# A change to a kernel

A Trainium2 kernel in raw Bass. Each change is traced through the code before it is run; then its result is given, and at the end why.

## The inputs

The reference program's inputs, by name, type and shape:

~~~text
x: float32 [16, 128, 256]
ctx_2048: float32 [16, 128, 256]
itok_BxS_0_1023: int32 [16, 128]
L0_attn_W_qkv: float32 [768, 256]
L0_attn_W_o: float32 [256, 256]
L0_xattn_W_kvc: float32 [256, 64]
L0_xattn_W_dq: float32 [256, 96]
L0_xattn_W_uq: float32 [96, 2048]
L0_xattn_W_qr: float32 [96, 1024]
L0_xattn_W_uk: float32 [64, 2048]
L0_xattn_W_kr: float32 [64, 64]
L0_xattn_W_uv: float32 [64, 2048]
L0_xattn_W_o: float32 [2048, 256]
L0_ffn_gate_w: float32 [16, 256]
L0_ffn_w_gate: float32 [16, 256, 176]
L0_ffn_w_up: float32 [16, 256, 176]
L0_ffn_w_down: float32 [16, 176, 256]
L0_ffn_sw_gate: float32 [256, 352]
L0_ffn_sw_up: float32 [256, 352]
L0_ffn_sw_down: float32 [352, 256]
~~~

## The kernel

This version passes the check below. Parts that the changes do not touch are left out, as marked.

~~~python
from contextlib import ExitStack
import numpy as np
import concourse.bass as bass
from concourse import mybir
ALU = mybir.AluOpType
ACT = mybir.ActivationFunctionType
AX = mybir.AxisListType
F32 = mybir.dt.float32
BF16 = mybir.dt.bfloat16
I32 = mybir.dt.int32
U32 = mybir.dt.uint32
P = 128
TILES, CM = 16, 256
CC = CM // P
H, HD = 16, 16
# ... lines 16 to 18 left out
LOOKBACK = 8
NEG = -1e30
# ... lines 21 to 24 left out
NTOK = TILES * P
SCALE_A = HD ** -0.5
SCALE_B = float(np.float32(1.0) / np.sqrt(XHD + R).astype(np.float32))
# ... lines 28 to 31 left out
def layer(nc, io, y_out):
    ctx = ExitStack()
    with ctx:
# ... lines 35 to 45 left out
        key_pos = sb("key_pos", [P, P])
# ... lines 47 to 83 left out
        seg = sb("seg", [P, 1], I32)
        seg_f = sb("seg_f", [P, 1])
        mask_d = sb("mask_d", [P, P])
        mask_b = sb("mask_b", [P, P])
# ... lines 88 to 108 left out
        x2 = sb("x2", [P, CM])
# ... lines 110 to 170 left out
        const_in = sem("const_in")
# ... lines 172 to 182 left out
        xT_in, x_in_s, ctxT_in, seg_in = sem("xT_in"), sem("x_in_s"), sem("ctxT_in"), sem("seg_in")
        (chain_a_rope, chain_a_att, chain_a_norm, chain_b_latent, chain_b_mask, chain_b_max, chain_b_att,
         chain_b_norm, chain_c_top, chain_c_choose, chain_c_slot, chain_c_mid, chain_d_mid, chain_e_norm) = (
            sem(f"chain_{n}") for n in ("a_rope", "a_att", "a_norm", "b_latent", "b_mask", "b_max", "b_att",
                                        "b_norm", "c_top", "c_choose", "c_slot", "c_mid", "d_mid", "e_norm"))
# ... lines 188 to 222 left out
        b_mask = sem("b_mask")
        b_score_psum = sem("b_score_psum")
        b_score = sem("b_score")
# ... lines 226 to 234 left out
        b_rstd = sem("b_rstd")
        b_x2 = sem("b_x2")
        c_row = sem("c_row")
# ... lines 238 to 254 left out
        y_out_s = sem("y_out_s")
# ... lines 256 to 266 left out
        def at(eng, s, value):
            if not isinstance(value, int) or value > 0:
                eng.wait_ge(s, value)
        def link(eng, s, base):
            n = [0]
            def f(ins):
                n[0] += 1
                ins.then_inc(s, 1)
                eng.wait_ge(s, base + n[0])
            return f
        def two_ago(e, i, back):
            if isinstance(i, int):
                return e - 1
            return e - 1 if back <= 2 else e
        def alone(eng):
            eng.sem_inc(waited, 1)
# ... lines 283 to 295 stand in the diff
            with eng.Fori(1, E // D_RING) as i:
                for k in range(D_RING):
                    step(i, k)
            for k in range(3):
                step(E // D_RING, k)
        def have(i, k, n):
            if isinstance(i, int):
                return 0 <= D_RING * i + k - n < E
            return True
        block = ctx.enter_context(nc.Block())
        @block.sync
        def _(eng):
# ... lines 308 to 338 left out
            def load_expert(i, k):
                e = D_RING * i + k
                at(eng, d_gu_psum, e - D_RING + 1 if not isinstance(i, int) or i else 0)
                eng.dma_start(ew[:, k, :, :], io["ew"][bass.ds(e, 1), :, :].rearrange(
                    "e (c p) n -> p (e c) n", p=P)).then_inc(ew_in[k], 16)
            def load_slots(i, k):
                e = D_RING * i + k
                at(eng, d_copied, e - D_RING + 1 if not isinstance(i, int) or i else 0)
                at(eng, d_xT_psum, e - D_RING + 1 if not isinstance(i, int) or i else 0)
                eng.dma_start(ex[:, k, :], slots_dram[bass.ds(e * CAP, CAP), :]).then_inc(ex_in[k], 16)
            for k in range(D_RING):
                load_expert(0, k)
            def store_shared(t):
# ... lines 352 to 358 stand in the diff
                if b is not None:
# ... lines 360 to 376 stand in the diff
            with eng.Fori(1, E // D_RING) as i:
                for k in range(D_RING):
                    load_slots(i, k)
                    load_expert(i, k)
            for n in range(2):
                eng.wait_ge(d_added[n], 16 * E // 2)
            tokens = "(g p j) c -> g p (j c)"
            ov = y_out.rearrange("b s c -> (b s) c").rearrange(tokens, p=P, j=4)
            for g in range(4):
# ... lines 386 to 393 left out
        def _(eng):
# ... lines 395 to 407 left out
            def a_turn(t):
                if isinstance(t, int) and t == 0:
                    eng.wait_ge(const_in, 16 * 10)
# ... lines 411 to 439 left out
            def a_turn_out(t):
                eng.wait_ge(a_att, t + 1)
                for c in range(CC):
                    mm = turn(SA[3][:, P * c:P * c + P], att_a[:, P * c:P * c + P])
                mm.then_inc(a_attT_psum, 1)
            def a_out(t):
                if isinstance(t, int) and t == 0:
# ... lines 447 to 451 left out
            def b_input(t):
                if isinstance(t, int) and t == 0:
# ... lines 454 to 488 left out
            def b_scores(t, g):
                if g % 2 == 0:
                    eng.wait_ge(b_rope, 4 * t + 2 + g)
                    eng.wait_ge(b_nope, 2 * t + 1 + g // 2)
                if g < 2:
                    eng.wait_ge(b_rot, 4 * t + 3 + g)
                elif g == 3:
                    eng.wait_ge(b_score, 4 * t + 1)
                for j in range(4):
                    h = 4 * g + j
                    qq, kk = (qq_e, kk_e) if h % 2 == 0 else (qq_o, kk_o)
                    mm = eng.matmul(SB[(1 + g) % 3][:, P * j:P * j + P], qq[:, h // 2, :], kk[:, :],
                                    start=True, stop=True)
                mm.then_inc(b_score_psum, 1)
            def b_turn(t, g):
                eng.wait_ge(b_weights, 4 * t + g + 1)
                eng.wait_ge(b_score, 4 * t + min(g + 2, 4))
                if g == 3:
                    eng.wait_ge(b_pT, 4 * t + 1)
                for j in range(4):
                    mm = turn(SB[(2 + g) % 3][:, P * j:P * j + P], prob_b[:, 4 * g + j, :])
                mm.then_inc(b_pT_psum, 1)
# ... lines 511 to 517 left out
            def b_out(t, half):
                eng.wait_ge(b_attT, 2 * t + half + 1)
                for j in range(4 * half, 4 * half + 4):
                    mm = eng.matmul(SB[0][:, 0:CM], att_bT[:, j, :], wvo[:, j, :],
                                    start=j == 0, stop=j == H // 2 - 1)
                if half == 1:
                    mm.then_inc(b_wo, 1)
            def c_turn(t):
                eng.wait_ge(b_x2, t + 1)
                at(eng, c_y, t)
                for c in range(CC):
                    mm = turn(SC[:, P * c:P * c + P], x2[:, P * c:P * c + P])
                mm.then_inc(c_xT_psum, 1)
            def c_router(t):
                eng.wait_ge(c_xT, t + 1)
                for c in range(CC):
                    mm = eng.matmul(SC[:, 0:E], x2T[:, c, :], wgate[:, c, :], start=c == 0, stop=c == CC - 1)
                mm.then_inc(c_logit_psum, 1)
            def c_up(t, half):
                if half == 0:
                    eng.wait_ge(c_slot, t + 1)
                else:
                    eng.wait_ge(c_mid, 2 * t + 1)
                for c in range(CC):
                    mm = eng.matmul(SC[:, 0:2 * SH], x2T[:, c, :], wsh[:, c, 2 * SH * half:2 * SH * (half + 1)],
                                    start=c == 0, stop=c == CC - 1)
                mm.then_inc(c_gu_psum, 1)
            def c_ranks(t):
                eng.wait_ge(c_chosen, t + 1)
                eng.wait_ge(c_logit, t + 1)
                eng.matmul(SC[:, 0:E], earlier[:, :], chosen_bf[:, :], start=True, stop=False)
                eng.matmul(SC[:, 0:E], ones_bf[:, :], seen_bf[:, :], start=False, stop=True).then_inc(c_rank, 1)
            def c_turn_mid(t):
                eng.wait_ge(c_mid, 2 * t + 2)
                for c in range(3):
                    n = min(P, SI - P * c)
                    mm = turn(SC[0:n, P * c:P * c + P], sh_mid[:, P * c:P * c + n])
                mm.then_inc(c_midT_psum, 1)
            def c_out(t):
                eng.wait_ge(c_midT, t + 1)
                for c in range(3):
                    n = min(P, SI - P * c)
                    mm = eng.matmul(SC[:, 0:CM], sh_midT[0:n, c, :], wshd[0:n, c, :], start=c == 0, stop=c == 2)
                mm.then_inc(c_down, 1)
# ... lines 562 to 567 left out
                        mm.then_inc(wqk_psum, 1)
            def multiply_wvo():
                eng.wait_ge(wvo_in, 16 * 4)
                for h in range(H):
                    j, odd = h // 2, h % 2
                    if h in (8, 12):
                        eng.wait_ge(wqk_sb, h // 4 - 1)
                    wox = wox_lo[:, h, :] if h < 8 else wox_hi[(h - 8) // 4][:, h % 4, :]
                    mm = eng.matmul(bank[(6, 7, 4, 5)[j // 2]][KVC * odd:KVC * odd + KVC, CM * (j % 2):CM * (j % 2) + CM],
# ... lines 577 to 639 stand in the diff
                    b_out(b, 0)
                if a is not None:
# ... lines 642 to 649 stand in the diff
                if have(i, k, 0):
                    e = D_RING * i + k
                    eng.wait_ge(ex_in[k], 16 * (i + 1))
                    at(eng, d_xT, two_ago(e, i, 0))
                    for c in range(CC):
                        mm = turn(bank[k % 2][:, P * c:P * c + P], ex[:, k, P * c:P * c + P])
                    mm.then_inc(d_xT_psum, 1)
                if have(i, k, 1):
                    e, s = D_RING * i + k - 1, (k - 1) % D_RING
# ... lines 659 to 682 left out
            eng.wait_ge(c_y, TILES)
            run_experts(expert, eng)
        @block.scalar
        def _(eng):
# ... lines 687 to 706 left out
            def a_exps(t):
                eng.wait_ge(a_score, 4 * t + 4)
                at(eng, a_av, t)
                for j in range(4):
                    eng.activation(prob_a[:, 4 * j:4 * j + 4, :], SA[j][:, :].rearrange("p (g q) -> p g q", q=P),
                                   ACT.Exp, scale=SCALE_A).then_inc(a_exp, 1)
# ... lines 713 to 737 left out
            def b_exps(t, g):
                eng.wait_ge(b_score, 4 * t + g + 1)
# ... lines 740 to 745 left out
            def b_prob_copy(t, g):
                eng.wait_ge(b_pT_psum, 4 * t + g + 1)
                at(eng, b_av, 2 * t)
                eng.activation(prob_bT[:, 4 * g:4 * g + 4, :], SB[(2 + g) % 3][:, :].rearrange(
                    "p (j q) -> p j q", q=P), ACT.Copy).then_inc(b_pT, 1)
# ... lines 751 to 755 left out
            def c_input_copy(t):
                eng.wait_ge(b_x2, t + 1)
                at(eng, c_sent, 16 * TOPK * t)
                at(eng, y_out_s, 32 * t)
                eng.activation(row[:, 0:CM], x2[:, :], ACT.Copy).then_inc(c_row, 1)
                eng.wait_ge(c_xT_psum, t + 1)
                at(eng, c_gu_psum, 2 * t)
                eng.activation(x2T[:, :, :], SC[:, 0:CM].rearrange("p (c q) -> p c q", q=P),
                               ACT.Copy).then_inc(c_xT, 1)
            def c_router_exp(t):
                eng.wait_ge(c_logit, t + 1)
                eng.wait_ge(c_top, t + 1)
                eng.activation(gexp[:, :], logit[:, :], ACT.Exp, bias=neg_top[:, :],
                               accum_out=gsum[:, :]).then_inc(c_gexp, 1)
            def c_gate_exp(t, half):
                eng.wait_ge(c_gu_psum, 2 * t + half + 1)
                at(eng, c_mid, 2 * t)
                eng.activation(sh_exp[:, half, :], SC[:, 0:SH], ACT.Tanh, scale=0.5).then_inc(c_gexp2, 1)
            def c_mid_copy(t):
                eng.wait_ge(c_midT_psum, t + 1)
                at(eng, c_down, t)
                eng.activation(sh_midT[:, 0:2, :], SC[:, 0:2 * P].rearrange("p (c q) -> p c q", q=P), ACT.Copy)
                eng.activation(sh_midT[0:SI - 2 * P, 2, :], SC[0:SI - 2 * P, 2 * P:3 * P],
                               ACT.Copy).then_inc(c_midT, 1)
# ... lines 780 to 782 left out
                    eng.activation(wqk[:, 512 * b:512 * b + 512], bank[4 + b][0:QC, :], ACT.Copy).then_inc(wqk_sb, 1)
            def copy_wvo():
                for n, b in enumerate((6, 7, 4, 5)):
                    eng.wait_ge(wvo_psum, n + 1)
                    eng.activation(wvo[:, 2 * n:2 * n + 2, :], bank[b][:, :].rearrange("p (j o) -> p j o", o=CM),
                                   ACT.Copy).then_inc(wvo_sb, 1)
            for dst, name in ((cos_a, "cos_a"), (sin_a, "sin_a"), (ident, "ident"), (cos_b, "cos_b"),
                              (sin_b, "sin_b"), (key_pos, "key_pos"), (slot_base, "slot_base"),
                              (expert_no, "expert_no"), (earlier, "earlier")):
# ... lines 792 to 846 stand in the diff
                if not isinstance(i, int) or i:
                    eng.wait_ge(d_down, e - D_RING + 1)
                eng.dma_start(ewd[:, k, :, :], io["ewd"][bass.ds(e, 1), :, :].rearrange(
                    "e (c p) n -> p (e c) n", c=2)).then_inc(ewd_in[k], 16)
            def expert(i, k):
                if have(i, k, 0):
                    load_down(i, k)
                    e = D_RING * i + k
                    eng.wait_ge(d_xT_psum, e + 1)
# ... lines 856 to 879 left out
        def _(eng):
            def a_rope(t):
                eng.wait_ge(a_qk_psum, t + 1)
                then = link(eng, chain_a_rope, 3 * t)
                pairs = "p (i two) -> p i two"
                eng.tensor_tensor(qk_cos[:, :], SA[0][:, :], cos_a[:, :], ALU.mult)
# ... lines 886 to 888 left out
                eng.tensor_tensor(dst[:, :, 0:1], src[:, :, 1:2], tab[:, :, 0:1], ALU.mult)
                then(eng.tensor_tensor(dst[:, :, 1:2], src[:, :, 0:1], tab[:, :, 1:2], ALU.mult))
                then(eng.tensor_tensor(qk_rot[:, :], qk_cos[:, :], qk_sin[:, :], ALU.add))
                then(eng.tensor_tensor(qk_sq[:, :], qk_rot[:, :], qk_rot[:, :], ALU.mult))
                at(eng, a_rs, t)
                eng.tensor_reduce(qk_ss[:, :], qk_sq[:, :].rearrange("p (i d) -> p i d", d=HD), AX.X, ALU.add)\
                   .then_inc(a_ss, 1)
            def a_scale(t):
                eng.wait_ge(a_rs, t + 1)
                at(eng, a_tr, 2 * t)
                eng.tensor_tensor(qk_pad[:, :, 0:HD], qk_rot[:, :].rearrange("p (i d) -> p i d", d=HD),
                                  qk_rs[:, :, None].to_broadcast([P, 2 * H, HD]), ALU.mult).then_inc(a_qk, 1)
            def a_normalise(t):
                eng.wait_ge(a_raw_turned, t + 1)
                then = link(eng, chain_a_att, t)
# ... lines 904 to 906 left out
                eng.tensor_tensor(att_a[:, :].rearrange("p (h d) -> p h d", d=HD), heads[:, :, 0:HD],
                                  rec_a[:, :, None].to_broadcast([P, H, HD]), ALU.mult).then_inc(a_att, 1)
            def norm(which, res, out, then, var_s, rstd_s, t, done_s):
                then(eng.bn_stats(stats[which][:, :], res[:, :]))
                alone(eng)
                eng.bn_aggr(mv[which][:, :], stats[which][:, :]).then_inc(var_s, 1)
                eng.wait_ge(rstd_s, t + 1)
                eng.tensor_scalar(out[:, :], res[:, :], mv[which][:, 0:1], rstd[which][:, :],
                                  ALU.subtract, ALU.mult).then_inc(done_s, 1)
            def a_residual(t):
                eng.wait_ge(a_wo, t + 1)
                eng.wait_ge(x_in_s, 16 * (t + 1))
                eng.tensor_tensor(res_a[:, :], SA[1][:, 0:CM], x_in[:, :], ALU.add).then_inc(a_res, 1)
# ... lines 920 to 922 left out
                norm("a", res_a, x1, link(eng, chain_a_norm, t), a_var, a_rstd, t, a_x1)
            def b_rotate_keys(t):
                eng.wait_ge(b_qc, t + 1)
                at(eng, b_score_psum, 4 * t)
                then = link(eng, chain_b_latent, t)
                eng.tensor_tensor(kr_cos[:, :], SB[0][:, P:2 * P], cos_b[:, :], ALU.mult)
                then(eng.tensor_tensor(kr_sin[:, :], SB[0][:, 2 * P:3 * P], sin_b[:, :], ALU.mult))
                eng.tensor_tensor(kk_e[R:2 * R, :], kr_cos[R:2 * R, :], kr_sin[R:2 * R, :], ALU.add)
                eng.tensor_tensor(kk_o[0:R, :], kr_cos[0:R, :], kr_sin[0:R, :], ALU.add).then_inc(b_keys, 1)
            def b_rotate(t, half):
                at(eng, b_rope, 4 * t)
                for use, dst, tab, bk in ((0, qr_cos, cos_b, SB[1]), (1, qr_sin, sin_b, SB[2])):
                    eng.wait_ge(b_q_psum, 6 * t + 3 * half + use + 1)
                    eng.tensor_tensor(dst[:, half, :].rearrange("p (j q) -> p j q", q=P),
                                      bk[:, :].rearrange("p (j q) -> p j q", q=P),
                                      tab[:, None, :].to_broadcast([P, 4, P]), ALU.mult).then_inc(b_rot, 1)
            def b_rotate_add(t, half):
                eng.wait_ge(b_rot, 4 * t + 2 * half + 2)
                at(eng, b_score_psum, 4 * t)
# ... lines 942 to 960 stand in the diff
                alone(eng)
                for j in range(4):
                    h = 4 * g + j
                    ins = eng.tensor_tensor_reduce(score_b[:, h, :], SB[(1 + g) % 3][:, P * j:P * j + P],
                                                   mask_b[:, :], SCALE_B, -3.0e38, ALU.add, ALU.max,
                                                   max_b[:, h:h + 1])
                then(ins)
                eng.tensor_scalar(negmax_b[:, 4 * g:4 * g + 4], max_b[:, 4 * g:4 * g + 4], -1.0, None,
                                  ALU.mult).then_inc(b_score, 1)
            def b_weigh(t, g):
                eng.wait_ge(b_prob, 4 * t + g + 1)
                heads = slice(4 * g, 4 * g + 4)
                link(eng, chain_b_att, 4 * t + g)(eng.reciprocal(rec_b[:, heads], den_b[:, heads]))
                eng.tensor_tensor(prob_b[:, heads, :], prob_b[:, heads, :],
                                  rec_b[:, heads, None].to_broadcast([P, 4, P]), ALU.mult).then_inc(b_weights, 1)
            def b_residual(t):
                eng.wait_ge(b_wo, t + 1)
# ... lines 978 to 984 stand in the diff
                eng.wait_ge(c_logit_psum, t + 1)
                at(eng, c_gexp, t)
                eng.tensor_copy(logit[:, :], SC[:, 0:E]).then_inc(c_logit, 1)
                eng.wait_ge(c_logit, t + 1)
                eng.tensor_reduce(neg_top[:, :], logit[:, :], AX.X, ALU.max, negate=True).then_inc(c_top, 1)
            def c_choose(t):
                eng.wait_ge(c_gexp, t + 1)
                then = link(eng, chain_c_choose, 14 * t)
                then(eng.reciprocal(grec[:, :], gsum[:, :]))
                then(eng.tensor_scalar(gprob[:, :], gexp[:, :], grec[:, :], None, ALU.mult))
                alone(eng)
                then(eng.max(top8[:, :], gprob[:, :]))
                alone(eng)
                then(eng.max_index(top_no[:, :], top8[:, :], gprob[:, :]))
                then(eng.tensor_copy(top_nof[:, :], top_no[:, :]))
                then(eng.tensor_scalar(chosen[:, 0, :], expert_no[:, :], top_nof[:, 0:1], None, ALU.is_equal))
                for k in range(1, TOPK):
                    then(eng.scalar_tensor_tensor(chosen[:, k % 2, :], expert_no[:, :], top_nof[:, k:k + 1],
                                                  chosen[:, (k - 1) % 2, :], ALU.is_equal, ALU.add))
                mask = chosen[:, (TOPK - 1) % 2, :]
                at(eng, c_rank, t)
                eng.tensor_copy(chosen_bf[:, :], mask).then_inc(c_chosen, 1)
                then(eng.tensor_tensor(wsel[:, :], gprob[:, :], mask, ALU.mult))
                then(eng.tensor_reduce(wsum[:, 0:1], wsel[:, :], AX.X, ALU.add))
                then(eng.tensor_scalar(wsum[:, 1:2], wsum[:, 0:1], 1e-20, None, ALU.add))
                then(eng.reciprocal(wrec[:, :], wsum[:, 1:2]))
                at(eng, c_sent, 16 * TOPK * t)
                then(eng.tensor_scalar(row[:, CM:CM + E], wsel[:, :], wrec[:, :], None, ALU.mult))
                eng.tensor_scalar(row[:, ROWW - 1:ROWW].bitcast(I32), row[:, ROWW - 1:ROWW].bitcast(I32),
                                  float(P), None, ALU.add).then_inc(c_row, 1)
            def c_slots(t):
                eng.wait_ge(c_rank, t + 1)
                then = link(eng, chain_c_slot, 3 * t)
                eng.tensor_tensor(slot_u[:, :], slot_base[:, :], SC[:, 0:E], ALU.subtract)
                then(eng.scalar_tensor_tensor(slot_v[:, :], SC[:, 0:E], float(CAP), chosen[:, (TOPK - 1) % 2, :],
                                              ALU.is_lt, ALU.mult))
                eng.tensor_tensor(seen_bf[:, :], seen_bf[:, :], chosen_bf[:, :], ALU.add)
                then(eng.tensor_tensor(slot_s[:, :], slot_u[:, :], slot_v[:, :], ALU.mult))
                alone(eng)
                then(eng.max(slot8[:, :], slot_s[:, :]))
                at(eng, c_sent, 16 * TOPK * t)
                eng.tensor_scalar(slot_no[:, :], slot8[:, :], -1.0, float(NOSLOT), ALU.mult, ALU.add)\
                   .then_inc(c_slot, 1)
            def c_middle(t, half):
                eng.wait_ge(c_gexp2, 2 * t + half + 1)
                then = link(eng, chain_c_mid, 2 * t + half)
                then(eng.scalar_tensor_tensor(sh_act[:, half, :], sh_exp[:, half, :], 1.0, SC[:, 0:SH],
                                              ALU.add, ALU.mult))
                at(eng, c_midT_psum, t)
                eng.scalar_tensor_tensor(sh_mid[:, SH * half:SH * half + SH], sh_act[:, half, :], 0.5,
                                         SC[:, SH:2 * SH], ALU.mult, ALU.mult).then_inc(c_mid, 1)
            def c_result(t):
                eng.wait_ge(c_down, t + 1)
                at(eng, y_out_s, 32 * t)
                eng.tensor_copy(y_sb[:, :], SC[:, 0:CM]).then_inc(c_y, 1)
            for tile in (qk_pad, v_a, seen_bf):
                eng.memset(tile[:], 0.0).then_inc(dve_setup, 1)
            eng.wait_ge(dve_setup, 3)
            eng.memset(v_a[:, :, HD:HD + 1], 1.0)
# ... lines 1044 to 1091 stand in the diff
                    e, s = D_RING * i + k - 1, (k - 1) % D_RING
                    b = bank[2 + s % 2]
                    eng.wait_ge(d_exp, e + 1)
                    then = link(eng, chain_d_mid, e)
                    then(eng.scalar_tensor_tensor(e_act[:, s % 2, :], e_exp[:, s % 2, :], 1.0, b[:, 0:EI],
                                                  ALU.add, ALU.mult))
                    at(eng, d_midT_psum, two_ago(e, i, 1 - k))
                    eng.scalar_tensor_tensor(e_mid[:, s % 2, :], e_act[:, s % 2, :], 0.5, b[:, EI:2 * EI],
                                             ALU.mult, ALU.mult).then_inc(d_mid, 1)
                if have(i, k, 1):
# ... lines 1102 to 1106 left out
                if have(i, k, 3):
# ... lines 1108 to 1111 left out
                    eng.tensor_scalar(e_out[:, s % 2, :], bank[6 + s % 2][:, 0:CM], e_weight[:, s:s + 1],
                                      None, ALU.mult).then_inc(d_out, 1)
            run_experts(expert, eng)
            for g in range(4):
                eng.wait_ge(yl_in[g], 32)
                then = link(eng, chain_e_norm, 2 * g)
                fin = fin_in[0][g]
                then(eng.tensor_tensor(fin, fin, fin_in[1][g], ALU.add))
# ... lines 1120 to 1126 left out
        def _(eng):
            def root(var_ap, eps_tile, out, chain, base, done_s, eps, scale=None):
                alone(eng)
                if scale is None:
                    ins = eng.tensor_scalar(eps_tile, var_ap, eps, None, ALU.add)
                else:
                    ins = eng.tensor_scalar(eps_tile, var_ap, scale, eps, ALU.mult, ALU.add)
                link(eng, chain, base)(ins)
                n = eps_tile.shape[1]
                eng.tensor_tensor(out, eps_tile, minus_half[:, 0:n], ALU.pow).then_inc(done_s, 1)
            def b_copy(t):
                eng.wait_ge(a_x1, t + 1)
# ... lines 1139 to 1144 stand in the diff
                root(qk_ss[:, :], qk_ms[:, :], qk_rs[:, :], chain_a_rs, t, a_rs, RMS_EPS, 1.0 / HD)
            def a_causal(t):
                for j in range(4):
                    eng.wait_ge(a_exp, 4 * t + j + 1)
                    alone(eng)
                    pj = prob_a[:, 4 * j:4 * j + 4, :]
                    eng.affine_select(out=pj, in_=pj, compare_op=ALU.is_ge, fill=zero, base=0,
                                      pattern=[[0, 4], [1, P]], channel_multiplier=-1).then_inc(a_masked, 1)
            def a_norm_root(t):
                eng.wait_ge(a_var, t + 1)
# ... lines 1155 to 1160 left out
            def c_send(t):
                eng.wait_ge(c_slot, t + 1)
                eng.wait_ge(c_row, 2 * t + 2)
                if isinstance(t, int) and t == 0:
                    eng.wait_ge(zeros_out, 16 * (E + 2))
                alone(eng)
                for k in range(TOPK):
                    eng.indirect_dma_start(
                        out=slots_dram[:, :], out_offset=bass.IndirectOffsetOnAxis(ap=slot_no[:, k:k + 1], axis=0),
                        in_=row[:, :], in_offset=None, bounds_check=last_slot, oob_is_err=False)\
                       .then_inc(c_sent, 16)
            zero = eng.to_reg(0.0)
            last_slot, last_row = eng.to_reg(E * CAP - 1), eng.to_reg(NTOK + P - 1)
# ... lines 1174 to 1187 stand in the diff
                    b_norm_root(b)
            run_steps(step, eng)
            def expert(i, k):
                if have(i, k, 3):
                    e, s = D_RING * i + k - 3, (k - 3) % D_RING
                    eng.wait_ge(d_out, e + 1)
                    at(eng, d_added[s % 2], 16 * earlier_pairs(i, k))
                    alone(eng)
                    eng.indirect_dma_start(
                        out=y_dram[s % 2][:, :],
                        out_offset=bass.IndirectOffsetOnAxis(ap=etok[:, s:s + 1], axis=0),
                        in_=e_out[:, s % 2, :], in_offset=None, bounds_check=last_row, oob_is_err=True,
                        compute_op=ALU.add).then_inc(d_added[s % 2], 16)
            eng.wait_ge(y_out_s, 32 * TILES)
            run_experts(expert, eng)
            for g in range(4):
                eng.wait_ge(e_var, g + 1)
                then = link(eng, chain_e_rstd, 2 * g)
                eng.tensor_scalar(fin_neg[:, g, :], fin_mv[:, g, :, 0], -1.0, None, ALU.mult)
                then(eng.tensor_scalar(fin_var[:, g, :], fin_mv[:, g, :, 1], LN_EPS, None, ALU.add))
                then(eng.tensor_tensor(fin_rstd[:, g, :], fin_var[:, g, :], minus_half[:, 0:4], ALU.pow))
                eng.tensor_tensor(fin_bias[:, g, :], fin_neg[:, g, :], fin_rstd[:, g, :], ALU.mult).then_inc(e_rstd, 1)
def _tables():
    pos = np.arange(P, dtype=np.float32)
    inv_a = (1.0 / np.float32(10000.0) ** (np.arange(0, HD, 2, dtype=np.float32) / np.float32(HD))).astype(np.float32)
    ang_a = np.repeat(pos[:, None] * inv_a[None, :], 2, axis=1)
    sign_a = np.tile(np.array([-1, 1], np.float32), HD // 2)
    half = R // 2
    inv_b = (1.0 / np.float32(10000.0) ** (np.arange(half, dtype=np.float32) / np.float32(half))).astype(np.float32)
    ang_b = np.tile((pos[:, None] * inv_b[None, :]).T, (4, 1))
    sign_b = np.tile(np.repeat(np.array([-1, 1], np.float32), half), 2)[:, None]
    p = np.arange(P)
    return {
        "ident": np.eye(P, dtype=np.float32),
        "cos_a": np.tile(np.cos(ang_a), (1, 2 * H)).astype(np.float32),
# ... lines 1223 to 1229 stand in the diff
        "token_no": (p - P).astype(np.int32)[:, None],
        "empty_no": (NTOK + p).astype(np.int32)[:, None],
    }
def _layouts(i):
    T = np.ascontiguousarray
    wqr = i["L0_xattn_W_qr"].reshape(QC, H // 2, 2, R)[:, :, ::-1, :]
    swapped = np.concatenate([wqr[..., R // 2:], wqr[..., :R // 2]], axis=-1)
    wkr = i["L0_xattn_W_kr"]
    wkr_s = np.concatenate([wkr[:, R // 2:], wkr[:, :R // 2]], axis=1)
    g, u = i["L0_ffn_sw_gate"], i["L0_ffn_sw_up"]
    return {
# ... lines 1241 to 1243 left out
        "seg": T(i["itok_BxS_0_1023"]),
        "wqkvT": T(i["L0_attn_W_qkv"].T),
        "woT": T(i["L0_attn_W_o"].T),
        "wkvc2": T(np.concatenate([i["L0_xattn_W_kvc"]] * 2, axis=1)),
        "wdq": T(i["L0_xattn_W_dq"]),
        "wkr2": T(np.concatenate([wkr, wkr, wkr_s, wkr_s], axis=1)),
        "wqr": T(np.concatenate([wqr.reshape(QC, H * R), swapped.reshape(QC, H * R)], axis=1)),
# ... lines 1251 to 1255 left out
        "wsh": T(np.concatenate([g[:, :SH], u[:, :SH], g[:, SH:], u[:, SH:]], axis=1)),
        "wshd": T(i["L0_ffn_sw_down"]),
        "ew": T(np.concatenate([i["L0_ffn_w_gate"], i["L0_ffn_w_up"]], axis=2)),
        "ewd": T(i["L0_ffn_w_down"]),
    }
def kernel(**inputs):
# ... lines 1262 to 1265 left out
    for name, a in {**_layouts({k: np.asarray(v) for k, v in inputs.items()}), **_tables()}.items():
        arrays[f"in_{name}"] = a
        io[name] = nc.dram_tensor(f"in_{name}", a.shape, mybir.dt.from_np(a.dtype), kind="ExternalInput").ap()
    y = nc.dram_tensor("out_y", (TILES, P, CM), F32, kind="ExternalOutput").ap()
# ... lines 1270 to 1272 left out
~~~

## The check

Each version is built for the chip and then run in the instruction-level simulator with its race detector on. The run must end, and the outputs must be finite and agree with the reference within bounds. A version can fail by a data race, a semaphore race, a deadlock, NaN or inf, wrong values, a read of memory that it has not written, or a refusal by the build. The simulator fills memory that was never written with NaN and refuses most reads of bytes that still belong to an earlier tile.

## Change 1, to the kernel above

~~~diff
--- before.py
+++ after.py
@@ -283,13 +283,15 @@
         def earlier_pairs(i, k):
             return 2 * i + (k - 3) // 2
         def run_steps(step, eng):
-            step(0, None, None)
-            step(1, 0, None)
-            step(2, 1, 0)
-            with eng.Fori(3, TILES) as i:
-                step(i, i - 1, i - 2)
-            step(None, TILES - 1, TILES - 2)
-            step(None, None, TILES - 1)
+            step(0, None, None, None)
+            step(1, 0, None, None)
+            step(2, 1, 0, None)
+            step(3, 2, 1, 0)
+            with eng.Fori(4, TILES) as i:
+                step(i, i - 1, i - 2, i - 3)
+            step(None, TILES - 1, TILES - 2, TILES - 3)
+            step(None, None, TILES - 1, TILES - 2)
+            step(None, None, None, TILES - 1)
         def run_experts(step, eng):
             for k in range(D_RING):
                 step(0, k)
@@ -352,7 +354,7 @@
                 eng.wait_ge(c_y, t + 1)
                 eng.dma_start(y_dram[0][bass.ds(t * P, P), :], row[:, 0:CM]).then_inc(y_out_s, 16)
                 eng.dma_start(y_dram[1][bass.ds(t * P, P), :], y_sb[:, :]).then_inc(y_out_s, 16)
-            def step(a, b, c):
+            def step(a, b, c, d):
                 if a is not None and not (isinstance(a, int) and a == 0):
                     at(eng, a_qkv, a)
                     load_xT(a)
@@ -360,17 +362,16 @@
                     at(eng, b_in_psum, b)
                     eng.dma_start(ctxT[:, :, :], io["ctxT"][bass.ds(b, 1), :, :].rearrange(
                         "b (c p) s -> p (b c) s", p=P)).then_inc(ctxT_in, 16)
-                    at(eng, b_mask, 2 * b)
+                    at(eng, b_mask, b)
                     eng.dma_start(seg[:, :], io["seg"][bass.ds(b, 1), :].rearrange("b s -> s b"))\
                        .then_inc(seg_in, 16)
                 if a is not None:
                     at(eng, a_res, a)
                     eng.dma_start(x_in[:, :], io["x"][bass.ds(a, 1), :, :].rearrange("b s c -> (b s) c"))\
                        .then_inc(x_in_s, 16)
-                if c is not None and not (isinstance(c, int) and c == 0):
-                    store_shared(c - 1)
+                if d is not None:
+                    store_shared(d)
             run_steps(step, eng)
-            store_shared(TILES - 1)
             eng.wait_ge(c_sent, 16 * TOPK * TILES)
             for k in range(D_RING):
                 load_slots(0, k)
@@ -577,63 +578,64 @@
                                     uvT[:, h, :], wox, start=True, stop=True)
                     if h % 4 == 3:
                         mm.then_inc(wvo_psum, 1)
-            def step(a, b, c):
+            def step(a, b, c, d):
                 if a is not None:
                     a_project(a)
                 if b is not None:
                     b_input(b)
+                if d is not None:
+                    c_ranks(d)
                 if a is not None:
                     a_project_v(a)
-                if b is None and c is None:
+                if isinstance(a, int) and a == 0:
                     multiply_wqk()
                 if b is not None:
                     b_latent(b)
-                if c is not None:
-                    c_turn(c)
+                if d is not None:
+                    c_up(d, 0)
                 if b is not None:
                     b_queries(b, 0)
-                if c is not None:
-                    c_router(c)
-                if b is not None:
                     b_queries(b, 1)
                     b_scores(b, 0)
                     b_scores(b, 1)
-                if c is not None:
-                    c_ranks(c)
+                if d is not None:
+                    c_up(d, 1)
                 if a is not None:
                     a_turn(a)
                 if b is not None:
                     b_scores(b, 2)
-                    b_scores(b, 3)
-                if c is not None:
-                    c_up(c, 0)
                 if a is not None:
                     a_scores(a, 0)
                     a_scores(a, 1)
                 if b is not None:
-                    b_turn(b, 0)
+                    b_scores(b, 3)
                 if a is not None:
                     a_scores(a, 2)
                     a_scores(a, 3)
-                if b is None and c is None:
+                if d is not None:
+                    c_turn_mid(d)
+                if b is not None:
+                    b_turn(b, 0)
+                    b_turn(b, 1)
+                if d is not None:
+                    c_out(d)
+                if isinstance(a, int) and a == 0:
                     multiply_wvo()
-                if b is not None:
-                    b_turn(b, 1)
-                if c is not None:
-                    c_up(c, 1)
                 if b is not None:
                     b_turn(b, 2)
                     b_turn(b, 3)
+                if c is not None:
+                    c_turn(c)
                 if a is not None:
                     a_values(a)
                 if b is not None:
                     b_values(b, 0)
+                if c is not None:
+                    c_router(c)
                 if a is not None:
                     a_turn_raw(a)
                 if b is not None:
                     b_values(b, 1)
-                if c is not None:
-                    c_turn_mid(c)
                 if a is not None:
                     a_turn_out(a)
                 if b is not None:
@@ -642,8 +644,6 @@
                     a_out(a)
                 if b is not None:
                     b_out(b, 1)
-                if c is not None:
-                    c_out(c)
             eng.wait_ge(wqkv_in, 16)
             run_steps(step, eng)
             def expert(i, k):
@@ -792,55 +792,52 @@
                 eng.dma_start(dst[:, :], io[name]).then_inc(const_in, 16)
             eng.dma_start(row[:, ROWW - 1:ROWW].bitcast(I32), io["token_no"]).then_inc(const_in, 16)
             eng.wait_ge(dve_setup, 4)
-            def step(a, b, c):
+            def step(a, b, c, d):
                 if b is not None:
                     b_input_copy(b)
                 if a is not None:
                     a_value_copy(a)
-                if b is None and c is None:
+                if isinstance(a, int) and a == 0:
                     copy_wqk()
                 if b is not None:
                     b_latent_copy(b)
-                if c is not None:
-                    c_input_copy(c)
+                if d is not None:
+                    c_gate_exp(d, 0)
                 if b is not None:
                     b_nope_copy(b, 0)
-                if c is not None:
-                    c_router_exp(c)
-                if b is not None:
                     b_nope_copy(b, 1)
                     b_exps(b, 0)
+                if d is not None:
+                    c_gate_exp(d, 1)
                 if a is not None:
                     a_q_copy(a)
                     a_k_copy(a)
                 if b is not None:
                     b_exps(b, 1)
                     b_exps(b, 2)
-                if c is not None:
-                    c_gate_exp(c, 0)
+                if a is not None:
+                    a_exps(a)
+                if d is not None:
+                    c_mid_copy(d)
                 if b is not None:
                     b_prob_copy(b, 0)
                     b_exps(b, 3)
                     b_prob_copy(b, 1)
-                if a is not None:
-                    a_exps(a)
-                if b is not None:
                     b_prob_copy(b, 2)
+                    b_prob_copy(b, 3)
+                if isinstance(a, int) and a == 0:
+                    copy_wvo()
                 if c is not None:
-                    c_gate_exp(c, 1)
-                if b is not None:
-                    b_prob_copy(b, 3)
-                if b is None and c is None:
-                    copy_wvo()
+                    c_input_copy(c)
                 if a is not None:
                     a_raw_copy(a)
                 if b is not None:
                     b_att_copy(b, 0)
                     b_att_copy(b, 1)
+                if c is not None:
+                    c_router_exp(c)
                 if a is not None:
                     a_att_copy(a)
-                if c is not None:
-                    c_mid_copy(c)
             run_steps(step, eng)
             def load_down(i, k):
                 e = D_RING * i + k
@@ -942,19 +939,9 @@
                 for dst, rows in ((qq_e, slice(R, 2 * R)), (qq_o, slice(0, R))):
                     eng.tensor_tensor(dst[rows, 4 * half:4 * half + 4, :].rearrange("p j q -> p (j q)"),
                                       qr_cos[rows, half, :], qr_sin[rows, half, :], ALU.add).then_inc(b_rope, 1)
-            def b_window(t):
-                eng.wait_ge(seg_in, 16 * (t + 1))
-                at(eng, b_score, 4 * t)
-                then = link(eng, chain_b_mask, 3 * t)
-                then(eng.tensor_copy(seg_f[:, :], seg[:, :]))
-                then(eng.tensor_scalar(mask_d[:, :], key_pos[:, :], seg_f[:, :], None, ALU.subtract))
-                then(eng.tensor_scalar(mask_b[:, :], mask_d[:, :], 0.0, NEG, ALU.is_gt, ALU.mult))
-                eng.tensor_scalar(mask_d[:, :], mask_d[:, :], -float(LOOKBACK), NEG, ALU.is_lt, ALU.mult)\
-                   .then_inc(b_mask, 1)
-                eng.wait_ge(b_mask, 2 * t + 1)
-                eng.tensor_tensor(mask_b[:, :], mask_b[:, :], mask_d[:, :], ALU.add).then_inc(b_mask, 1)
-                eng.wait_ge(b_mask, 2 * t + 2)
             def b_maxima(t, g):
+                if g == 0:
+                    eng.wait_ge(b_mask, t + 1)
                 eng.wait_ge(b_score_psum, 4 * t + g + 1)
                 at(eng, b_prob, 4 * t)
                 then = link(eng, chain_b_max, 4 * t + g)
@@ -978,7 +965,7 @@
                 eng.wait_ge(b_keep, t + 1)
                 eng.tensor_tensor(res_b[:, :], SB[0][:, 0:CM], x1_keep[:, :], ALU.add).then_inc(b_res, 1)
                 eng.wait_ge(b_res, t + 1)
-                at(eng, c_row, t)
+                at(eng, c_row, 2 * t - 1)
                 at(eng, c_xT_psum, t)
                 norm("b", res_b, x2, link(eng, chain_b_norm, t), b_var, b_rstd, t, b_x2)
             def c_logits(t):
@@ -1044,48 +1031,46 @@
             eng.memset(ones_bf[:, :], 1.0).then_inc(dve_setup, 1)
             eng.wait_ge(dve_setup, 4)
             eng.wait_ge(const_in, 16 * 10)
-            def step(a, b, c):
+            def step(a, b, c, d):
+                if d is not None:
+                    c_slots(d)
                 if a is not None:
                     a_rope(a)
                 if b is not None:
                     b_rotate_keys(b)
-                    b_window(b)
+                if d is not None:
+                    c_middle(d, 0)
+                if b is not None:
                     b_rotate(b, 0)
-                if c is not None:
-                    c_logits(c)
-                if b is not None:
                     b_rotate_add(b, 0)
                     b_rotate(b, 1)
-                if c is not None:
-                    c_choose(c)
-                if b is not None:
                     b_maxima(b, 0)
                 if a is not None:
                     a_scale(a)
                 if b is not None:
                     b_rotate_add(b, 1)
                     b_maxima(b, 1)
-                if c is not None:
-                    c_slots(c)
-                if b is not None:
                     b_weigh(b, 0)
+                if d is not None:
+                    c_middle(d, 1)
+                if b is not None:
                     b_maxima(b, 2)
                     b_weigh(b, 1)
-                if c is not None:
-                    c_middle(c, 0)
-                if b is not None:
                     b_maxima(b, 3)
                     b_weigh(b, 2)
                     b_weigh(b, 3)
+                if d is not None:
+                    c_result(d)
                 if c is not None:
-                    c_middle(c, 1)
+                    c_logits(c)
                 if a is not None:
                     a_normalise(a)
+                if c is not None:
+                    c_choose(c)
+                if a is not None:
                     a_residual(a)
                 if b is not None:
                     b_residual(b)
-                if c is not None:
-                    c_result(c)
             run_steps(step, eng)
             def expert(i, k):
                 if have(i, k, 1):
@@ -1139,6 +1124,18 @@
                 at(eng, b_res, t)
                 alone(eng)
                 eng.tensor_copy(x1_keep[:, :], x1[:, :]).then_inc(b_keep, 1)
+            def b_window(t):
+                eng.wait_ge(seg_in, 16 * (t + 1))
+                at(eng, b_score, 4 * t)
+                then = link(eng, chain_b_mask, 3 * t)
+                alone(eng)
+                then(eng.tensor_copy(seg_f[:, :], seg[:, :]))
+                alone(eng)
+                then(eng.tensor_scalar(mask_d[:, :], key_pos[:, :], seg_f[:, :], None, ALU.subtract))
+                then(eng.tensor_tensor(mask_b[:, :], mask_d[:, :], mask_d[:, :], ALU.mult))
+                alone(eng)
+                eng.tensor_scalar(mask_b[:, :], mask_b[:, :], float(LOOKBACK * LOOKBACK) / 4, NEG,
+                                  ALU.is_gt, ALU.mult).then_inc(b_mask, 1)
             def a_root(t):
                 eng.wait_ge(a_ss, t + 1)
                 at(eng, a_qk, t)
@@ -1174,14 +1171,15 @@
             eng.memset(ex[:, :, :], 0.0).then_inc(pool_zeros, 1)
             eng.memset(minus_half[:, :], -0.5).then_inc(pool_zeros, 1)
             eng.wait_ge(pool_zeros, 2)
-            def step(a, b, c):
+            eng.wait_ge(const_in, 16 * 10)
+            def step(a, b, c, d):
                 if b is not None:
                     b_copy(b)
+                    b_window(b)
+                if d is not None:
+                    c_send(d)
                 if a is not None:
                     a_root(a)
-                if c is not None:
-                    c_send(c)
-                if a is not None:
                     a_causal(a)
                     a_norm_root(a)
                 if b is not None:
@@ -1223,7 +1221,7 @@
         "sin_a": np.tile(np.sin(ang_a) * sign_a, (1, 2 * H)).astype(np.float32),
         "cos_b": np.cos(ang_b).astype(np.float32),
         "sin_b": (np.sin(ang_b) * sign_b).astype(np.float32),
-        "key_pos": np.tile(p.astype(np.float32), (P, 1)),
+        "key_pos": np.tile((p + LOOKBACK / 2).astype(np.float32), (P, 1)),
         "slot_base": np.tile((NOSLOT - CAP * np.arange(E)).astype(np.float32), (P, 1)),
         "expert_no": np.tile(np.arange(E, dtype=np.float32), (P, 1)),
         "earlier": (p[:, None] < p[None, :]).astype(mybir.dt.np(BF16)),
~~~

### Trace

1. Diff hunks in order.
- `run_steps`: a fourth argument `d`, one tile behind `c`; prologue 0 to 3, loop 4 to 15, three tail steps.
- sync: the seg load waits `b_mask >= b`; `store_shared(d)` replaces `store_shared(c - 1)` and the trailing call.
- PE: `c_ranks`, `c_up`, `c_turn_mid`, `c_out` move to `d`; `c_turn` and `c_router` stay with `c`, later in the step. `b_scores(b, 3)` and `b_turn` shift around `a_scores`.
- ACT: gate and mid copies go to `d`; `a_exps` precedes `b_prob_copy(b, 0)`.
- DVE: `b_window` leaves, `b_maxima` waits `b_mask`, `b_residual` waits `c_row >= 2t-1`, and the c-work is split.
- Pool: a new `b_window` with a squared test and a `const_in` wait.
- Table: `key_pos` plus `LOOKBACK / 2`.

2. Trip coverage. Tile 0 has a in step 0, b in 1, c in 2, d in 3. The loop at i=4 is (4,3,2,1), and at i=15 (15,14,13,12). The tails give (-,15,14,13), (-,-,15,14), (-,-,-,15). Every tile meets each stage once. `isinstance(a, int) and a == 0` holds only in step 0, so `multiply_wqk`, `multiply_wvo` and their copies still run once. `c_send(0)` is called with integer 0 in step 3, so its `zeros_out` wait survives.

3. SC, one bank shared by tiles d and c=d+1. PE order: ranks(d), up(d,0), up(d,1), turn_mid(d), out(d), turn(c), router(c). Could turn(c) overwrite the down product? `at(eng, c_y, t)` with t=d+1 needs `c_result(d)`. Ranks in the next step waits `c_logit`, after SC has been copied out. up(d,0) waits `c_slot`, which follows both SC reads in `c_slots`; up(d,1) waits `c_mid` 2d+1; turn_mid waits 2d+2; out waits `c_midT`. Each overwrite follows its reader.

4. Buffers that now live across a step. `x2T` of d is read by both ups; its next writer, `c_input_copy(c)`, waits `c_gu_psum >= 2c`, which is both ups of d. `chosen_bf` and `chosen` of d are read by `c_slots(d)`, first on DVE, before `c_choose(c)`; PE's read is covered by `c_rank >= c`. `seen_bf` changes after `c_rank(d)` and is read by ranks(c) only after `c_chosen`, which DVE issues later in its strict FIFO. `row[:, 0:CM]` waits `c_sent` for d and `y_out_s >= 32c`, meaning both stores of d. `row`'s other columns wait for `c_sent` as well. `gexp` is overwritten after `c_logit(c)`, which DVE produces after it chose d.

5. `x2` and `c_row`. Increments per tile are ACT's copy, then DVE's last row write. For b=3 the wait is 5: ACT and DVE of tiles 0 and 1 give 4, and ACT of tile 2 gives 5. Could DVE's increment for tile 2 supply the fifth instead? `c_choose(2)` waits `c_gexp`, produced after `c_xT` and so after that ACT copy in ACT order. ACT of tile 3 needs the new `x2`. At b=0 the value is -1 and `at` skips it; at b=1 it is 1, the first ACT copy. `c_xT_psum >= t` covers PE's read. The wait has one meaning.

6. `b_window` on Pool. `link` starts at 3t, and three `then` calls follow: copy, subtract, square. The last instruction increments `b_mask` once, so tile t ends at t+1, matching `eng.wait_ge(b_mask, t + 1)` and sync's `b_mask >= b`. The previous mask's reads: `at(eng, b_score, 4 * t)` waits all four groups' maxima before anything is rewritten. `mask_d` and `seg_f` now have only Pool as writer, each dependent step behind its chain wait. `key_pos` is read after `const_in` 160: nine table DMAs plus token_no, 16 each. ACT issues them before its own `dve_setup` wait, so Pool's added wait closes no cycle.

7. Mask values. Before, differences from -8 to 0 were allowed. Now d+4 lies in [-4,4], its square is at most 16, and the threshold is 64/4 = 16 with `is_gt`. At d=0 the square is 16, allowed; at d=1 it is 25, masked; at d=-8 it is 16, allowed; at d=-9 it is 25. Small integers are exact in fp32, and for distant tokens rounding cannot approach 16. The sum of two NEG terms was never needed. No printed line uses `key_pos` elsewhere.

8. Operand legality. All window operands are SBUF, so the Trainium skill's bar on GpSimd touching PSUM is not met. The pointer scalar `seg_f[:, :]` is [P,1] fp32 and `is_gt` with `mult` are the ops DVE used. Pool in this kernel already runs `tensor_scalar`, `tensor_copy` and `tensor_tensor`. The Trainium skill does not list which comparisons GpSimd takes in `tensor_scalar`; this is a residual build risk. The skill warns that GpSimd cores do not order consecutive instructions across partitions; each access here stays in its own partitions and waits anyway.

9. Deadlock, first half of step i. DVE starts with `c_slots(d)`, waiting on PE `c_ranks(d)`, behind `a_project(a)` and `b_input(b)`; printed producers for those are previous-step work or early copies. Some of their lines are left out. up(d,0) follows, then ACT gate(d,0) after `b_latent_copy`, DVE middle(d,0) after `b_rotate_keys`, and rotation proceeds. PE up(d,1), after scores 1, needs that middle. Gate(d,1) follows `b_exps(b, 0)`, which needs maxima 0, placed earlier. maxima 0 needs the mask: Pool does `b_copy(b)` and the window first, neither needing this step's DVE. `c_send(d)` needs `c_slot(d)`, and `a_root` follows in time for `a_scale`.

10. Deadlock, middle. ACT `b_exps(b, 2)` needs maxima 2, which needs `b_weigh(b, 0)` and middle(d,1), both supplied. `a_exps` waits all `a_scores`; PE reaches score 3 through `b_scores(b, 3)`, needing only `b_score` 4t+1. Then turn_mid(d), `c_mid_copy`, and `b_turn(b, 0)`. `b_turn(b, 1)` needs weigh 1 and `b_score` 4t+3, already past on DVE; `c_out(d)` needs a copy ACT issued before the prob copies. No loop found.

11. Deadlock, end. turn(c) needs `c_result(d)`, on DVE after weigh 3. `c_input_copy(c)` needs sync's store of d, after `c_y`. Router, `c_logits(c)`, `a_turn_raw`, `a_normalise`, then ACT attention copies fed by `b_values`, `c_router_exp(c)`, `c_choose(c)`. `a_att_copy` needs `a_att`, ahead of choose on DVE; `a_residual` needs `a_out` after it. The chain descends. Sync loads `x_in(a)` before the store, needing only `a_res >= a`.

12. Banks for the moved b-work. scores 3 takes SB[1] after group 0 is read (`b_score` 4t+1). Turn 0 takes SB[2] after 4t+2, turn 1 SB[0] after 4t+3, turn 2 SB[1] after 4t+4, and turn 3 SB[2] after `b_pT` 4t+1. The waits hold whatever the PE interleaving.

13. Tail. Tile 15's shared output is stored in the final step; `y_out_s >= 32 * TILES` and `c_y >= TILES` still gate the experts.

14. Weighing. The riskiest new access is Pool rewriting `mask_b` that DVE reads; `at(eng, b_score, 4 * t)` and the `b_mask` wait close it both ways. What remains is unseen lines and the Pool comparison op. The forecast is a pass.

Verdict before the run: it passes the check (chance of passing: 85 in 100).

### Result

The version passed the check.

## Why change 1 passed

A near version failed with a data race:

~~~text
RaceCondition: Single-core race (core 0)
WRITE(x2) without proper synchronization with prior op READ(x2) which is Activation instruction #153, but this WRITE is only synchronized with Activation instructions through #152.
Prior Instruction I-1800 : ACT Activation wait:S[y_out_s]>=32 out=[dt.float32@row_set:[[273, 128], [1, 256]]] in=[dt.float32@x2_set:[[256, 128], [1, 256]], 0, 1, 0] func=ActivationFunctionType.Copy  update:S[c_row]++1
[cut]
~~~

From that version to this one (the hunks that bear on the fault; 4 others are left out):

~~~diff
--- before.py
+++ after.py
@@ -965,5 +966,5 @@
                 eng.tensor_tensor(res_b[:, :], SB[0][:, 0:CM], x1_keep[:, :], ALU.add).then_inc(b_res, 1)
                 eng.wait_ge(b_res, t + 1)
-                at(eng, c_row, t)
+                at(eng, c_row, 2 * t - 1)
                 at(eng, c_xT_psum, t)
                 norm("b", res_b, x2, link(eng, chain_b_norm, t), b_var, b_rstd, t, b_x2)
@@ -1061,12 +1062,14 @@
                 if d is not None:
                     c_result(d)
-                if a is not None:
-                    a_normalise(a)
-                    a_residual(a)
-                if b is not None:
-                    b_residual(b)
                 if c is not None:
                     c_logits(c)
+                if a is not None:
+                    a_normalise(a)
+                if c is not None:
                     c_choose(c)
+                if a is not None:
+                    a_residual(a)
+                if b is not None:
+                    b_residual(b)
             run_steps(step, eng)
             def expert(i, k):
~~~

The easiest place to break was `x2`: DVE rewrites it in `b_residual(b)` while ACT's `c_input_copy(c)`, with c = b - 1, reads it for `row`.

`c_row` rises twice per tile: by ACT's copy, then by DVE's last row write. The near version ran `b_residual(b)` before `c_logits(c)` and `c_choose(c)`, behind only `at(eng, c_row, t)`. The message's `wait:S[y_out_s]>=32` is `32 * t` at t = 1, so the unordered read is tile 1's copy; the writer is likely `norm` for tile 2. Its wait is 2, and tile 0's two increments already meet it. `c_xT_psum` orders only PE's read.

This version closes the race twice. The wait is `2 * t - 1`: for tile 2 it is 3, reached in the order ACT 0, DVE 0, ACT 1. ACT 1's copy first waits for tile 0's sends, which wait for both of its increments, and DVE 1 waits `c_gexp`, which ACT raises after its copy, so the third is ACT's. Also, `c_choose(c)` again precedes `b_residual(b)` on DVE, and it waits `c_gexp`, which ACT raises after the copy.

The kernel before the change held the weak `at(eng, c_row, t)` safely through that same `c_choose` order. The rule, that a write must be properly synchronized with a prior read by another engine, comes from the message; the counts come from the code. In the four-stage version neither change alone is run.

The trace in hindsight. Step 5 decided it: it recounted `c_row` as two increments per tile and showed that 2b - 1 needs ACT's copy of tile b - 1, the pair the near version raced on. It did not say that `c_choose(c)` also stands before `b_residual(b)`; step 11 has only part of that order. Step 14 called `mask_b` the riskiest access, but the near run points at `x2`. Step 8's doubt about `is_gt` on Pool is settled for build and simulator, not for the chip. Steps 9 to 11 rested partly on left-out lines, such as the middle of `a_normalise`; the pass settles that this run did not deadlock.

To carry over. When stages that share a semaphore are reordered, recount its increments per tile against each wait's threshold, and check whether an earlier wait on the same queue had been covering a threshold that was too low.
